# A change to a kernel

A Trainium2 kernel in raw Bass. Each change is traced through the code before it is run; then its result is given, and at the end why.

## The inputs

From the reference program:

~~~python
kernel_name = 'mk_flamingo_gated_d1_seqx_r2_4460f4'
~~~

The reference program's inputs, by name, type and shape:

~~~text
x: float32 [4, 1024, 512]
ctx_1024: float32 [4, 1024, 512]
g_xattn: float32 [1]
g_ffn: float32 [1]
L0_ffn_w_gate: float32 [1536, 512]
L0_ffn_w_up: float32 [1536, 512]
L0_ffn_w_down: float32 [512, 1536]
~~~

## The kernel

This version passes the check below. Parts that the changes do not touch are left out, as marked.

~~~python
from contextlib import ExitStack
import concourse.bass as bass
import numpy as np
from concourse import mybir
ALU = mybir.AluOpType
ACT = mybir.ActivationFunctionType
AX = mybir.AxisListType
F32 = mybir.dt.float32
F16 = mybir.dt.float16
I16 = mybir.dt.int16
U16 = mybir.dt.uint16
B, T, H, NH, HD, I = 4, 1024, 512, 16, 32, 1536
N = B * T
NT = N // 128
OT = I // 128
CC = H // 128
NCH = N // 512
# ... lines 18 to 20 left out
QPOW, KPOW = 2.0 ** -5, 2.0 ** -6
NQ = B * NH // 4
NHALF = 2 * NQ
LEAD = 2
# ... lines 25 to 33 stand in the diff
    for b, steps in enumerate(STAT_STEPS):
        for i, g in enumerate(steps):
            jobs.setdefault(g - 4, []).append(("load", 8 * b + 8 + i))
            jobs.setdefault(g, []).append(("stat", 8 * b + 8 + i))
# ... lines 38 to 40 left out
def gate_weight_jobs():
# ... lines 42 to 44 left out
    for k in range(OT):
# ... lines 46 to 55 left out
    for k in range(OT):
        g, g1, g2 = (8 * k + (8 if k >= first else 0) for first in (3, 2, 1))
# ... lines 58 to 66 left out
def other_weight_jobs():
# ... lines 68 to 70 left out
    for m, u in ((1, 0), (2, 22)):
        for k in range(OT):
# ... lines 73 to 77 left out
        for k in range(OT):
# ... lines 79 to 85 left out
class Step:
    def __init__(self, g):
# ... lines 88 to 111 left out
        if 0 <= p and p + 2 < NQ and w in (0, 2, 6, 8, 10, 14):
            k = (0, 2, 6, 8, 10, 14).index(w)
# ... lines 114 to 128 left out
        last, inside = hf == NHALF - 1, self.inside and hf < NHALF - 1
        self.sum = (hf, s // 2) if last and s % 2 == 1 else (hf, {1: 0, 4: 2, 7: 1}[s]) if inside and s % 3 == 1 else None
# ... lines 131 to 136 left out
        elif last and s in (3, 5, 7):
# ... lines 138 to 155 left out
def all_steps():
# ... lines 157 to 160 left out
    for i, st in enumerate(steps):
# ... lines 162 to 164 left out
    for b, p in enumerate(DEVIATION_GROUPS):
# ... lines 166 to 171 left out
def x_tile(u, lag):
    cp, i = u // OT, u % OT - lag
# ... lines 174 to 185 left out
UNIT = {use: n for n, use in enumerate(UNIT_USES)}
# ... lines 187 to 206 left out
ALL_ORDER = ("w0", "x_row", "w1", "w2", "g_row", "s_row", "h_row", "u_row", "o_row")
BY_TENSOR = ("x_row", "u_row", "o_row")
# ... lines 209 to 214 left out
class Arena:
    def __init__(self, nc):
        self.nc, self.at, self.end = nc, (nc.sbuf_base + 63) // 64 * 64, nc.sbuf_usable_end // 64 * 64
    def __call__(self, name, shape, dt):
        size = int(np.prod(shape[1:])) * {F32: 4, F16: 2, I16: 2, U16: 2}[dt]
        t = self.nc.alloc_sbuf_tensor_at(name, shape, dt, offset=self.at)
        self.at += (size + 63) // 64 * 64
        assert self.at <= self.end, (name, self.at, self.end)
        return t
class Kernel:
    def __init__(self, nc, ctx, x, ctx_in, gx, gf, wg, wu, wd, cos_d, sin_d, id_d, bias_d, out):
# ... lines 226 to 228 left out
        self.xr = x.rearrange("b (i p) c -> b p i c", p=128)
        self.cr = ctx_in.rearrange("b (i p) c -> b p i c", p=128)
        self.x_rows = x.rearrange("b t c -> (b t) c")
        self.out_rows = out.rearrange("b t c -> (b t) c")
# ... lines 233 to 238 stand in the diff
        self.quad = quad = [ctx.enter_context(nc.psum_tensor(f"quad{i}", [128, 1024], F32)) for i in range(4)]
        self.score = [quad[2][:, 0:512], quad[2][:, 512:1024]]
        self.num, self.den = quad[3][:, 0:512], quad[3][:, 512:1024]
        A = Arena(nc)
# ... lines 243 to 247 left out
        self.mv1 = A("mv1", [128, NT, 2], F32)
        self.mv2 = A("mv2", [128, NT, 2], F32)
        self.rs1 = A("rs1", [128, NT], F32)
        self.nm1 = A("nm1", [128, NT], F32)
        self.rs2 = A("rs2", [128, NT], F32)
        self.nwt = [A(f"nwt{i}", [128, 8], F32) for i in range(4)]
        self.ymax = A("ymax", [128, NT], F32)
        self.red = A("red", [128, 12], F32)
        self.spread = A("spread", [128, 32], F32)
        self.column = A("column", [128, 128], F32)
# ... lines 258 to 264 stand in the diff
        self.tops = A("tops", [128, 1], F32)
        self.topq = A("topq", [128, 1], U16)
        start = A.at
        self.cos = A("cos", [128, 8, HD], F32)
# ... lines 269 to 271 left out
        self.reach = A("reach", [128, NT, 2], F32)
# ... lines 273 to 277 left out
        self.bias = nc.alloc_sbuf_tensor_at("bias", [32, T], F32, offset=A.at - 2 * 8192)
# ... lines 279 to 283 left out
        x2s_at = A.at
# ... lines 285 to 296 left out
        x_and_w = A.at
        self.xl = [A(f"xl{i}", [128, H], F32) for i in range(NXL)]
        A.at = x_and_w
# ... lines 300 to 302 left out
        early = A.at
        self.wi = A("wi", [128, 512], I16)
# ... lines 305 to 307 left out
        self.S = [A(f"S{i}", [128, 8, 4, 4, HD], F16) for i in range(2)]
# ... lines 309 to 311 left out
        gq_at = A.end - 2 * OT * N
        self.gq = nc.alloc_sbuf_tensor_at("gq", [128, OT, N], I16, offset=gq_at)
        A.at = early
        self.Wg = [A(f"Wg{i}", [128, CC, I], F16) for i in range(2)]
        self.xf = [A(f"xf{i}", [128, H], F32) for i in range(NXF)]
# ... lines 317 to 322 stand in the diff
        self.Wu = [[A(f"Wu{i}{j}", [128, CC, 128], F16) for j in range(2)] for i in range(2)]
        gt_at = A.at
        self.gt = [A(f"gt{i}", [128, GW], F32) for i in range(NGT)]
        self.sgm = [A(f"sgm{i}", [128, GW], F32) for i in range(NSG)]
        self.sgq = [A(f"sgq{i}", [128, GW], U16) for i in range(NSG)]
        self.ident16 = A("ident16", [128, 128], F16)
        assert A.at <= gq_at
        A.at = gt_at
# ... lines 331 to 348 stand in the diff
        self.d_cg = [sem(f"d_cg{i}") for i in range(4)]
        self.d_xg = [sem(f"d_xg{i}") for i in range(4)]
        self.d_xl = [sem(f"d_xl{i}") for i in range(NXL)]
        self.d_st = [[sem(f"d_st{i}{j}") for j in range(2)] for i in range(2)]
        self.d_crow = [sem(f"d_crow{i}") for i in range(2)]
        self.d_x2s = sem("d_x2s")
        self.d_xl2 = [sem(f"d_xl2{i}") for i in range(2)]
        self.d_acc = [sem(f"d_acc{i}") for i in range(2)]
        self.d_wl = [sem(f"d_wl{i}") for i in range(NWL)]
# ... lines 358 to 368 stand in the diff
        self.pe_score, self.pe_pv, self.pe_den = sem("pe_score"), sem("pe_pv"), sem("pe_den")
        self.pe_tden, self.pe_tnum = sem("pe_tden"), sem("pe_tnum")
        self.pe_prj, self.pe_down, self.pe_all = sem("pe_prj"), sem("pe_down"), sem("pe_all")
        self.a_tg, self.a_bias = sem("a_tg"), sem("a_bias")
# ... lines 373 to 375 left out
        self.a_xhi, self.a_ev, self.a_gq = sem("a_xhi"), sem("a_ev"), sem("a_gq")
        self.a_sig, self.a_top, self.a_uabs = sem("a_sig"), sem("a_top"), sem("a_uabs")
        self.a_pab, self.a_uq, self.a_oh = sem("a_pab"), sem("a_uq"), sem("a_oh")
# ... lines 379 to 384 left out
        self.v_mx, self.v_sgq, self.v_top, self.v_gmax = sem("v_mx"), sem("v_sgq"), sem("v_top"), sem("v_gmax")
        self.v_g2, self.v_q, self.v_pab, self.v_pmax = sem("v_g2"), sem("v_q"), sem("v_pab"), sem("v_pmax")
        self.v_oq, self.v_ol, self.v_out, self.v_all = sem("v_oq"), sem("v_ol"), sem("v_out"), sem("v_all")
# ... lines 388 to 395 left out
    def bank(self, use, half):
        return self.quad[UNIT[use] % 2][:, 512 * half:512 * half + 512]
# ... lines 398 to 411 left out
    def turned_x(self, i):
        return self.quad[i][:, :].rearrange("c (j t) -> c j t", t=128)
    def all_bank(self, name):
        return self.quad[2 if name == "x_row" else 0][:, 0:128]
# ... lines 416 to 431 left out
def columns(p):
    return p // 4, slice(128 * (p % 4), 128 * (p % 4) + 128)
QS = {n: k for k, n in enumerate(
    ("sx", "rx", "fg", "fu", "gv", "sg", "gr", "rg", "f2", "g2v", "s2", "g2r", "r2",
     "uv", "su", "ur", "ru", "fo", "ov", "so", "orr", "ro", "fin"))}
Q_OPS = ("x_row", "x_s", "x_r", "fg", "fu",
         "g_row", "g_v", "g_s", "g_r0", "g_r", "f2", "s_row",
         "h_row", "h_v", "h_s", "h_r0", "h_r",
# ... lines 440 to 461 stand in the diff
    if ch + 1 == NCH or ch == 0 and i > 0:
        return range(0)
    return range(OT, 2 * OT) if ch == 0 else range(OT * (ch + 1) + 3 * i, OT * (ch + 1) + 3 * i + 3)
def sync_program(e, K):
# ... lines 466 to 480 left out
        tile, sem, _ = K.x_row_buffer(n)
        e.dma_start(tile[:, :], K.x_rows[128 * n:128 * n + 128, :]).then_inc(sem, 16)
    def load_stack(p, w, half):
# ... lines 484 to 493 left out
        rows = slice(4 * half, 4 * half + 4)
        dst = (K.QA, K.KA)[w][p % 2][:, rows, :, :].rearrange("c i h t -> c (i h) t")
        e.dma_start_transpose(dst, K.S[w][:, rows, :, :, :].rearrange("t i h n d -> t (i h n d)")).then_inc(K.d_st[w][half], 16)
# ... lines 497 to 514 left out
    def store_weight(m, n):
        for i in range(2):
            src = K.wh[n % 2][i][:, :]
            if m < 2:
                dst = K.wt_d[m][i][128 * n:128 * n + 128, :]
            else:
                dst = K.wt_d[m][i][128 * (n // 3):128 * (n // 3) + 128, 512 * (n % 3):512 * (n % 3) + 512]
# ... lines 522 to 527 left out
            e.dma_start(dst, src).then_inc(K.d_wh[n % 2][i], 16)
    def load_x(n):
        if n >= NXF:
# ... lines 531 to 537 stand in the diff
    e.dma_start(K.cos[:, :, :], K.cos_d).then_inc(K.d_cs, 16)
    e.dma_start(K.sin[:, :, :], K.sin_d).then_inc(K.d_cs, 16)
    for n in range(4):
# ... lines 541 to 555 left out
    for st in STEPS:
# ... lines 557 to 572 left out
        if st.ffn_loads:
# ... lines 574 to 582 left out
            for n in range(NXF):
# ... lines 584 to 591 left out
                load_weight(*job[1:])
            if job[0] == "wstore":
                store_weight(*job[1:])
    def store_projection(n, dst_d):
        ot, cp = n
        k = (12 * cp + ot) if dst_d is K.gate_d else 48 + 4 * ot + cp
        e.wait_ge(K.a_ev, k + 1)
        e.dma_start(dst_d[ot, cp, :, :], K.ev[k % NEV][:, :]).then_inc(K.d_ev[k % NEV], 16)
    def load_wu(ot):
        if ot == 0:
            e.wait_ge(K.pe_prj, 36)
            for h in range(2):
                for i in range(2):
                    e.wait_ge(K.d_wh[h][i], 16 * 12)
        if ot >= 2:
            e.wait_ge(K.pe_prj, 48 + 4 * (ot - 2) + 4)
# ... lines 608 to 612 left out
    for cp in range(4):
        for ot in range(OT):
# ... lines 615 to 621 left out
            store_projection((ot, cp), K.gate_d)
# ... lines 623 to 626 left out
    def load_gate(n):
        cp, ot = n % 4, n // 4
        k = 12 * cp + ot
# ... lines 630 to 636 stand in the diff
            for h in range(2):
                for i in range(2):
# ... lines 639 to 644 stand in the diff
        if ot + 1 < OT:
# ... lines 646 to 702 stand in the diff
        e.wait_ge(K.d_out[k], 16 * len(range(k, NT, NXR)))
def tensor_program(e, K):
    ident = K.ident[:, :]
# ... lines 706 to 746 left out
    before = None
    for st in STEPS:
# ... lines 749 to 772 left out
        if st.out is not None:
            hf = st.out
            for half, src, sem, done in ((0, K.denT, K.a_den, K.pe_tden), (1, K.numT, K.a_num, K.pe_tnum)):
# ... lines 776 to 778 left out
                for i in range(4):
                    mm = e.transpose(ps[:, 128 * i:128 * i + 128], src[:, 128 * i:128 * i + 128], ident)
# ... lines 781 to 783 left out
        before = st
    def project(k, W, cp, h):
        z = k % 4
        c0 = 1024 * cp + 512 * h
        if h == 0 and k >= 4:
            e.wait_ge(K.a_ev, k - 3)
        if k < 48 and k % OT == 0:
            for j in range(NXS):
                e.wait_ge(K.d_xt[j], 16 * (c0 // 512) + 16)
# ... lines 793 to 799 stand in the diff
        e.transpose(K.all_bank(name), K.column[:, :], ident).then_inc(K.pe_all, 1)
    def warm(W, count):
        for n in range(count):
            e.matmul(K.quad[3][:, 0:512], W[:, 0, 0:128], W[:, 1, 0:512], start=True, stop=True)
# ... lines 804 to 809 left out
    for i, n in enumerate(BY_PE):
# ... lines 811 to 813 left out
        for j in range(2 * CC):
            mm = e.matmul(K.quad[i][:, 128 * j:128 * j + 128], K.xs[n % NXS][:, 128 * j:128 * j + 128], K.ident16[:, :], start=True, stop=True)
        mm.then_inc(K.pe_turn, 1)
    warm(K.Wg[0], 4)
    gate_tiles = [(cp, ot) for cp in range(4) for ot in range(OT)]
    halves = [(t, h) for h in range(2) for t in gate_tiles[:4]] + [(t, h) for t in gate_tiles[4:] for h in range(2)]
    for (cp, ot), h in halves:
        project(12 * cp + ot, lambda part, c: K.Wg[part][:, c, 128 * ot:128 * ot + 128], cp, h)
    for ot in range(OT):
        e.wait_ge(K.d_Wu[ot % 2], 32 * (ot // 2) + 32)
# ... lines 824 to 830 stand in the diff
    warm(K.Wd[0], 12)
    def down(ch, i, ot):
        n = 4 * ch + i
        k, z = ch % 2, n % 8
        ps = K.quad[z // 2][:, 512 * (z % 2):512 * (z % 2) + 512]
        sl = slice(128 * i, 128 * i + 128)
# ... lines 837 to 844 stand in the diff
    for ot in range(OT):
        for i in range(4):
            down(0, i, ot)
    for ch in range(1, NCH):
        for i in range(4):
            for ot in range(OT):
                down(ch, i, ot)
def scalar_program(e, K):
    def normalize(p, first, last):
        b = p // 4
        for i in range(first, last):
# ... lines 856 to 866 left out
            e.activation(K.xn[:, i, :], K.xg[p % 4][:, i, :], ACT.Identity, scale=K.rs1[:, n:n + 1], bias=K.nm1[:, n:n + 1]).then_inc(K.a_xn, 1)
    def key_bias(p):
# ... lines 869 to 875 left out
        e.activation(K.S[1][:, :, :, 3, 0:4], K.biasT[:, :, :, 4 * g:4 * g + 4].rearrange("t i n h -> t i h n"), ACT.Copy).then_inc(K.a_kb, 1)
    def high_part(p, w, half):
# ... lines 878 to 886 left out
        rows = slice(4 * half, 4 * half + 4)
        src = K.t1[w][:, rows, :].rearrange("t i (h d) -> t (i h) d", d=HD).unsqueeze(2).to_broadcast([128, 16, 2, HD])
        dst = K.S[w][:, rows, :, :, :].rearrange("t i h n d -> t (i h) n d")
        dst = dst[:, :, 0:3:2, :] if w else dst[:, :, 0:2, :]
        e.activation(dst, src, ACT.Copy).then_inc(K.a_hi, 1)
    def copy_part(p, w, half):
# ... lines 893 to 895 left out
        e.activation(K.bank(use, 0), K.t1[w][:, 4 * half:4 * half + 4, :].rearrange("t i c -> t (i c)"), ACT.Copy).then_inc(K.a_cp, 1)
    def exponent(hf, kt, h):
# ... lines 898 to 910 left out
        e.activation(K.Pb[pb][:, h, :], K.score[h % 2], ACT.Exp, scale=SCALE / (QPOW * KPOW)).then_inc(K.a_exp, 1)
    def high_weight(m, n, src):
# ... lines 913 to 915 left out
        e.activation(K.wh[n % 2][0][:, :], src, ACT.Copy).then_inc(K.a_wh, 1)
    e.wait_ge(K.pe_bias, 1)
    e.activation(K.biasT[:, :, 0:2, :], K.score[0][:, 0:256].rearrange("t (i n h) -> t i n h", n=2, h=16), ACT.Copy).then_inc(K.a_bias, 1)
# ... lines 919 to 927 left out
    for st in STEPS:
# ... lines 929 to 931 left out
        if st.num_out is not None:
# ... lines 933 to 938 left out
            e.activation(K.numT[:, :], K.num, ACT.Copy, scale=K.tg[:, 0:1]).then_inc(K.a_num, 1)
        if st.den_out is not None:
# ... lines 941 to 944 left out
            e.activation(K.denT[:, :], K.den, ACT.Copy).then_inc(K.a_den, 1)
# ... lines 946 to 954 left out
        for job in st.side:
            if job[0] == "whigh":
                high_weight(*job[1:], K.wq[job[2] % NWQ][:, :])
            if job[0] == "wround":
# ... lines 959 to 962 left out
                e.activation(K.wi[:, :], K.wl[k % 3][:, :], ACT.Copy).then_inc(K.a_wi, 1)
            if job[0] == "wrounded":
                m, k = job[1:]
                e.wait_ge(K.a_wi, 2 * k + 1)
                e.activation(K.wl[k % 3][:, :], K.wi[:, :], ACT.Copy).then_inc(K.a_wi, 1)
            if job[0] == "wnorm_1":
                e.wait_ge(K.v_all, ALL_NO["w0"])
                e.activation(K.wmx[:, 2:3], K.wmx[:, 1:2], ACT.Copy, scale=1.0 / 256.0).then_inc(K.a_wn, 1)
            if job[0] == "wnorm_3":
                e.wait_ge(K.v_wsc, 4)
                e.activation(K.wsc[:, :], K.wsc[:, :], ACT.Copy, scale=K.wmx[:, 3:4]).then_inc(K.a_wn, 1)
        for p, i in st.norm:
            normalize(p, i, i + 1)
    def high_x(n):
# ... lines 977 to 979 left out
        e.activation(K.xs[n % NXS][:, 0:H], K.xf[n % NXF][:, :], ACT.Copy, bias=-MAGIC).then_inc(K.a_xhi, 1)
    def evict(k):
        e.wait_ge(K.pe_prj, k + 1)
        if k >= NEV:
            e.wait_ge(K.v_mx, mx_no(k - NEV))
            e.wait_ge(K.d_ev[k % NEV], 16 * (k // NEV))
        e.activation(K.ev[k % NEV][:, :], K.quad[k % 4][:, :], ACT.Copy).then_inc(K.a_ev, 1)
    e.activation(K.ident16[:, :], K.ident[:, :], ACT.Copy).then_inc(K.a_id, 1)
    e.wait_ge(K.d_x2s, 16 * NQ)
    for n in range(8):
        if n == 4:
            e.wait_ge(K.pe_turn, 1)
            e.activation(K.x_columns(BY_PE[0]), K.turned_x(0), ACT.Copy).then_inc(K.d_xt[BY_PE[0]], 16)
        high_x(n)
    for cp in range(4):
        for ot in range(OT):
            evict(12 * cp + ot)
# ... lines 997 to 1001 left out
    sg, rg, ru = K.scalar(QS["sg"]), K.scalar(QS["rg"]), K.scalar(QS["ru"])
    def view(n):
        return K.gq[:, n // 4, GW * (n % 4):GW * (n % 4) + GW]
    def sigmoid(n, i):
        if i >= NSG:
# ... lines 1007 to 1020 stand in the diff
                    if n == 1:
                        e.wait_ge(K.v_all, ALL_NO["s_row"])
                        e.activation(K.top[:, :], K.red[:, 11:12], ACT.Copy, scale=rg).then_inc(K.a_top, 1)
# ... lines 1024 to 1062 stand in the diff
        if ch >= 2 and ot == 0:
            e.wait_ge(K.pe_down, 4 * (ch - 2) + 4)
        e.activation(K.oh[ch % 2][:, ot, :], K.oq[n % 2][:, :], ACT.Copy).then_inc(K.a_oh, 1)
    quantize_up(0)
    for n in range(len(TODO)):
        if n + 1 < len(TODO):
            quantize_up(n + 1)
        high_o(n)
def vector_program(e, K):
    def row_stats(m):
        tile, sem, count = K.x_row_buffer(m)
# ... lines 1074 to 1077 left out
    def row_max(hm, u):
# ... lines 1079 to 1086 left out
        e.tensor_reduce(cm[:, col:col + 1], K.quad[UNIT["max", hm, u] % 2][:, :], AX.X, ALU.max).then_inc(K.v_max, 1)
# ... lines 1088 to 1093 left out
    def low_part(p, w, half):
        rows = slice(4 * half, 4 * half + 4)
# ... lines 1096 to 1098 left out
        dst = K.S[w][:, rows, :, :, :].rearrange("t i h n d -> t (i h) n d")
        src = K.t1[w][:, rows, :].rearrange("t i (h d) -> t (i h) d", d=HD)
        if p > 0:
            e.wait_ge(K.a_cp, part_no(p - 1, w, half))
# ... lines 1103 to 1109 stand in the diff
    for i in range(2):
        e.memset(K.cm[i][:, :], 0.0).then_inc(K.v_cm, 1)
    e.memset(K.S[0][:, :, :, 3, :], QPOW * KPOW).then_inc(K.v_aux, 1)
    e.memset(K.S[1][:, :, :, 3, :], -1.0).then_inc(K.v_aux, 1)
# ... lines 1114 to 1118 left out
    def first_rotation(src, t1, rows, base):
        n = rows.stop - rows.start
        v = src[:, rows, :].rearrange("p i (h d) -> p i h d", d=HD)
# ... lines 1122 to 1139 left out
    first_rotation(K.cg[1], K.t1[1], slice(0, 8), 0)
    e.wait_ge(K.a_xn, 4)
    first_rotation(K.xn, K.t1[0], slice(0, 4), 4)
# ... lines 1143 to 1146 left out
    def everywhere(out, column, name):
        if name in BY_TENSOR:
            e.tensor_reduce(K.column[:, :], column.to_broadcast([128, 128]).unsqueeze(2), AX.X, ALU.max).then_inc(K.v_all, 1)
            e.wait_ge(K.pe_all, BY_TENSOR.index(name) + 1)
            e.tensor_reduce(out, K.all_bank(name), AX.X, ALU.max).then_inc(K.v_all, 1)
            return
        n = ALL_NO[name] - 9
        e.tensor_reduce(K.spread[:, :], column.to_broadcast([128, 32]).unsqueeze(2), AX.X, ALU.max).then_inc(K.v_all, 1)
# ... lines 1155 to 1158 left out
        for i in range(4):
            e.tensor_reduce(out[32 * i:32 * i + 32, :], K.turned[:, :], AX.X, ALU.max).then_inc(K.v_all, 1)
    def weight_now(job):
        what, m = job[:2]
        wm = K.wmx
        if what == "wmax":
# ... lines 1165 to 1169 left out
            e.tensor_reduce(K.wsc[:, 16 * k:16 * k + 16], K.wl[z][:, :].rearrange("p (b e) -> p b e", e=32), AX.X, ALU.max,
                            apply_absolute_value=True).then_inc(K.v_wmax, 1)
        elif what == "wscale" and m > 0:
# ... lines 1173 to 1176 left out
            e.tensor_reduce(wm[:, 4 * m:4 * m + 1], K.wsc[:, :], AX.X, ALU.max).then_inc(K.v_wsc, 1)
        elif what == "wscale_r":
            e.wait_ge(K.g_wsc, 2)
            e.tensor_reduce(K.wsc[:, :], K.wpair[:, :, :], AX.X, ALU.max).then_inc(K.v_wsc, 1)
        elif what == "wscale_i":
            e.wait_ge(K.v_wsc, 1)
            e.reciprocal(K.wrc[:, :], K.wsc[:, :]).then_inc(K.v_wsc, 1)
            e.tensor_reduce(wm[:, 0:1], K.wsc[:, :], AX.X, ALU.max).then_inc(K.v_wsc, 1)
# ... lines 1185 to 1197 left out
    def low_weight(m, k, src):
# ... lines 1199 to 1202 left out
        e.tensor_tensor(K.wh[h][1][:, :], src, K.wh[h][0][:, :], ALU.subtract).then_inc(K.v_wl, 1)
# ... lines 1204 to 1211 left out
    def aggregate(b):
# ... lines 1213 to 1215 left out
        e.tensor_reduce(K.ya[b][0], K.rmx[:, :, :], AX.X, ALU.max).then_inc(K.v_mv2, 1)
        e.tensor_reduce(K.ya[b][1], K.rmn[:, :, :], AX.X, ALU.min).then_inc(K.v_mv2, 1)
    def stats_no(p):
        return 12 * p + 12
    for st in STEPS:
# ... lines 1221 to 1250 left out
        if st.ffn_loads:
            for n in range(NXF):
# ... lines 1253 to 1258 left out
        if st.sum is not None and st.hf == NHALF - 1:
            n = st.sum[1]
# ... lines 1261 to 1263 left out
        if st.stats is not None:
            p, qc, part = st.stats
            g, c = p % 4, slice(4 * qc, 4 * qc + 4)
# ... lines 1267 to 1273 left out
            else:
                o, op = (K.rmx, ALU.max) if part == 1 else (K.rmn, ALU.min)
                e.tensor_reduce(o[:, c, g], K.x2s[:, c, :], AX.X, op).then_inc(K.v_st2, 1)
# ... lines 1277 to 1281 left out
    sc = {n: K.scalar(k) for n, k in QS.items()}
    def global_max(src, name):
        k = 2 * ("x_row", "g_row", "h_row", "u_row", "o_row", "s_row").index(name)
        e.tensor_reduce(K.red[:, k:k + 1], src, AX.X, ALU.max).then_inc(K.v_q, 1)
        e.wait_ge(K.v_q, Q_NO[name])
        everywhere(K.red[:, k + 1:k + 2], K.red[:, k:k + 1], name)
        e.wait_ge(K.v_all, ALL_NO[name])
        return K.red[:, k + 1:k + 2]
    def quant_scale(b, f, names, ops):
        v, s, r0, r = (sc[n] for n in names)
# ... lines 1292 to 1298 left out
    c = slice(8 * (B - 1), 8 * B)
# ... lines 1300 to 1304 left out
    e.tensor_reduce(K.mxt[:, 0:NT], K.reach[:, :, :], AX.X, ALU.max).then_inc(K.v_ymax, 1)
    e.wait_ge(K.v_ymax, 1)
    e.wait_ge(K.g_r2, r2_no(B - 1))
    e.tensor_tensor(K.ymax[:, :], K.mxt[:, 0:NT], K.rs2[:, :], ALU.mult).then_inc(K.v_ymax, 1)
    e.wait_ge(K.v_ymax, 2)
    b0 = global_max(K.ymax[:, :], "x_row")
    e.tensor_scalar(sc["sx"], b0, 1.0 / QMAX, 1e-12, ALU.mult, ALU.max).then_inc(K.v_q, 1)
    e.wait_ge(K.v_q, Q_NO["x_s"])
    e.reciprocal(sc["rx"], sc["sx"]).then_inc(K.v_q, 1)
    e.tensor_tensor(sc["fg"], sc["sx"], K.wmx[:, 2:3], ALU.mult).then_inc(K.v_q, 1)
    def quant_x(n):
# ... lines 1316 to 1318 left out
        e.tensor_scalar(K.xf[n % NXF][:, :], K.xf[n % NXF][:, :], sc["rx"], MAGIC, ALU.mult, ALU.add).then_inc(K.v_xq, 1)
    def low_x(n):
# ... lines 1321 to 1324 left out
        e.scalar_tensor_tensor(xs[:, H:2 * H], K.xf[n % NXF][:, :], MAGIC, xs[:, 0:H], ALU.subtract, ALU.subtract).then_inc(K.v_xlo, 1)
    def largest(k, col):
        e.wait_ge(K.a_ev, k + 1)
        e.tensor_reduce(K.mxt[:, col:col + 1], K.ev[k % NEV][:, :], AX.X, ALU.max, apply_absolute_value=True).then_inc(K.v_mx, 1)
    def highest(k, col):
        e.tensor_reduce(K.mxs[:, col:col + 1], K.ev[k % NEV][:, :], AX.X, ALU.max).then_inc(K.v_mx, 1)
# ... lines 1331 to 1338 left out
    for cp in range(4):
        for ot in range(OT):
            u = 12 * cp + ot
            largest(u, 4 * ot + cp)
# ... lines 1343 to 1351 left out
                elif job[0] == "wround":
                    round_weight(*job[1:])
                else:
                    weight_now(job)
# ... lines 1356 to 1362 stand in the diff
    global_max(K.mxs[:, :], "s_row")
    def view(n):
        return K.gq[:, n // 4, GW * (n % 4):GW * (n % 4) + GW]
    def round_sigmoid(n, i):
        e.wait_ge(K.a_sig, i + 1)
        e.tensor_scalar(K.sgq[n % NSG][:, :], K.sgm[n % NSG][:, :], 65536.0, 65535.0, ALU.mult, ALU.min).then_inc(K.v_sgq, 1)
# ... lines 1369 to 1378 stand in the diff
                    round_sigmoid(n, n)
                    e.wait_ge(K.v_sgq, n + 1)
                    e.tensor_tensor_reduce(out=K.sgm[k][:, :], in0=view(n), in1=K.sgq[k][:, :], scale=-1.0, scalar=0.0, op0=ALU.mult,
                                           op1=ALU.max, accum_out=K.mxg[:, n:n + 1]).then_inc(K.v_gmax, 1)
                else:
                    if n == 48:
# ... lines 1385 to 1389 left out
                        e.wait_ge(K.v_gmax, 48)
                        b2 = global_max(K.mxg[:, :], "h_row")
                        e.wait_ge(K.v_q, Q_NO["f2"])
# ... lines 1393 to 1423 stand in the diff
    quant_scale(bo, sc["fo"], ("ov", "so", "orr", "ro"), ("o_v", "o_s", "o_r0"))
    e.tensor_scalar(sc["fin"], sc["so"], K.wmx[:, 10:11], K.tg[:, 1:2], ALU.mult, ALU.mult).then_inc(K.v_q, 1)
    e.wait_ge(K.v_q, Q_NO["fin"])
    def make_oq(n):
        ch, ot = TODO[n]
        e.wait_ge(K.a_uq, n + 1)
# ... lines 1430 to 1436 stand in the diff
        e.tensor_tensor(K.ol[ch % 2][:, ot, :], K.oq[n % 2][:, :], K.oh[ch % 2][:, ot, :], ALU.subtract).then_inc(K.v_ol, 1)
    def make_o(n):
        if n == 0:
            make_oq(0)
        if n + 1 < len(TODO):
            make_oq(n + 1)
        low_o(n)
    for n in range(OT):
        make_o(n)
    for ch in range(NCH):
        for i in range(4):
            m = 4 * ch + i
            for n in operands_beside(ch, i):
                make_o(n)
            z = m % 8
            ps = K.quad[z // 2][:, 512 * (z % 2):512 * (z % 2) + 512]
            xr = K.xr2[m % NXR][:, :]
            e.wait_ge(K.pe_down, m + 1)
            e.wait_ge(K.d_xr[m % NXR], 16 * (m // NXR) + 16)
            e.scalar_tensor_tensor(xr, ps, sc["fin"], xr, ALU.mult, ALU.add).then_inc(K.v_out, 1)
def gpsimd_program(e, K):
    cb = K.cos[:, :, :].unsqueeze(2).to_broadcast([128, 8, 4, HD])
    sb = K.sin[:, :, :].unsqueeze(2).to_broadcast([128, 8, 4, HD])
    def rope(p, w, part):
        src = K.cg[(p + 1) % 4] if w else K.xn
        v = src[:, :, :].rearrange("p i (h d) -> p i h d", d=HD)
# ... lines 1463 to 1511 left out
    def deviation_1(first, last, base):
        c = slice(first, last)
        w = [t[:, 0:last - first] for t in K.nwt]
        if base == 0:
            e.wait_ge(K.g_half, 6)
        if first == 20:
            e.wait_ge(K.g_r2, R2)
        e.wait_ge(K.v_mv1, last)
        deviation(K.nwt, K.mv1[:, c, 1], K.rs1[:, c], K.g_r1, base)
        step_of(K.rs1[:, c], K.rs1[:, c], K.twice[:, 0:last - first], ALU.mult, K.g_r1, base + 8)
        step_of(w[0], K.mv1[:, c, 0], K.rs1[:, c], ALU.mult, K.g_r1, base + 9)
        step_of(K.nm1[:, c], w[0], K.minus[:, 0:last - first], ALU.mult, K.g_r1, base + 10)
    def deviation_2(b):
        c = slice(8 * b, 8 * b + 8)
# ... lines 1526 to 1531 left out
    def weight(job):
# ... lines 1533 to 1544 left out
        elif job[0] == "wscaled":
            m, k = job[1:]
            blk = K.wl[K.w_buffer(m, 12 + k)[0]][:, :].rearrange("p (b e) -> p b e", e=32)
            scale = K.wsc[:, 16 * k:16 * k + 16].unsqueeze(2).to_broadcast([128, 16, 32])
# ... lines 1549 to 1561 left out
            e.tensor_tensor(K.wq[k % NWQ][:, :].rearrange("p (b e) -> p b e", e=32), blk, scale, ALU.mult).then_inc(K.g_wq, 1)
# ... lines 1563 to 1568 left out
    def second_queries():
        rows = slice(4, 8)
# ... lines 1571 to 1584 left out
    for st in STEPS:
# ... lines 1586 to 1605 left out
        if st.sum is not None and st.hf < NHALF - 1:
            hf, n = st.sum
# ... lines 1608 to 1611 left out
    for half in range(2):
        c = slice(8 * (B - 1) + 4 * half, 8 * (B - 1) + 4 * half + 4)
# ... lines 1614 to 1620 left out
        K = Kernel(nc, ctx, x, ctx_in, gx, gf, wg, wu, wd, cos_d, sin_d, id_d, bias_d, out)
# ... lines 1622 to 1638 left out
def constants():
# ... lines 1640 to 1647 left out
    part = lambda a: (a.astype(np.float32).view(np.uint32) & np.uint32(0xFFFFF000)).view(np.float32)
# ... lines 1649 to 1652 left out
def kernel(**inputs):
# ... lines 1654 to 1660 left out
    for name, a in {**given, **constants()}.items():
        arrays[f"in_{name}_dram"] = a
        args.append(nc.dram_tensor(f"in_{name}_dram", a.shape, _mybir.dt.from_np(a.dtype), kind="ExternalInput").ap())
    args.append(nc.dram_tensor("out_0_dram", (B, T, H), _mybir.dt.float32, kind="ExternalOutput").ap())
# ... lines 1665 to 1667 left out
~~~

## The check

Each version is built for the chip and then run in the instruction-level simulator with its race detector on. The run must end, and the outputs must be finite and agree with the reference within bounds. A version can fail by a data race, a semaphore race, a deadlock, NaN or inf, wrong values, a read of memory that it has not written, or a refusal by the build. The simulator fills memory that was never written with NaN and refuses most reads of bytes that still belong to an earlier tile.

## Change 1, to the kernel above

~~~diff
--- before.py
+++ after.py
@@ -25,9 +25,9 @@
 NXL, NWL, NWQ, NP = 7, 4, 2, 6
 NXF, NXS, NEV, GW = 8, 4, 3, 1024
 NGT, NSG = 3, 2
-NUF, NUQ, NXR = 4, 3, 3
-LATE = 8
-NUA, NPA, AHEAD = 6, 12, 6
+NUW, NUD, NUQ, NXR = 4, 5, 3, 3
+LATE = 4
+NUA = 4
 STAT_STEPS = ((2, 3, 10, 11, 18, 19, 26, 27), tuple(range(35, 99, 8)), tuple(range(99, 163, 8)))
 def layer_norm_jobs():
     jobs = {}
@@ -233,6 +233,7 @@
         self.x2_d = nc.dram_tensor("x2_scratch", (N, H), F32).ap()
         self.x2r = self.x2_d.rearrange("(b i p) c -> b p i c", b=B, p=128)
         self.gate_d = nc.dram_tensor("gate_scratch", (OT, N // GW, 128, GW), F32).ap()
+        self.gated_d = nc.dram_tensor("gated_scratch", (OT, N // GW, 128, GW), I16).ap()
         self.up_d = nc.dram_tensor("up_scratch", (OT, N // GW, 128, GW), F32).ap()
         self.wt_d = [[nc.dram_tensor(f"wt{m}{j}_scratch", shape, F16).ap() for j in range(2)]
                      for m, shape in enumerate(((I, H), (I, H), (H, I)))]
@@ -258,7 +259,7 @@
         self.turned = A("turned", [32, 128], F32)
         self.qs = A("qs", [128, 24], F32)
         self.wmx = A("wmx", [128, 12], F32)
-        self.mxt = A("mxt", [128, 48], F32)
+        self.mxt = A("mxt", [128, 49], F32)
         self.mxs = A("mxs", [128, 48], F32)
         self.mxg = A("mxg", [128, 49], F32)
         self.top = A("top", [128, 1], I16)
@@ -317,6 +318,7 @@
         self.xs = [A(f"xs{i}", [128, 2 * H], F16) for i in range(NXS)]
         A.at = start
         self.x_hl = A("x_hl", [128, 2 * CC, N], F16)
+        ev_at = A.at
         self.ev = [A(f"ev{i}", [128, GW], F32) for i in range(NEV)]
         after_x = A.at
         assert after_x <= gq_at <= early
@@ -331,18 +333,23 @@
         self.Wd = [A(f"Wd{i}", [128, OT, H], F16) for i in range(2)]
         assert A.at <= gq_at
         A.at = start
-        self.uf = [A(f"uf{i}", [128, GW], F32) for i in range(NUF)]
-        self.uq = [A(f"uq{i}", [128, GW], I16) for i in range(NUQ)]
         self.oh = [A(f"oh{i}", [128, OT, 512], F16) for i in range(2)]
         self.ol = [A(f"ol{i}", [128, OT, 512], F16) for i in range(2)]
+        self.uq = [A(f"uq{i}", [128, 512], I16) for i in range(NUQ)]
         self.oq = [A(f"oq{i}", [128, 512], I16) for i in range(2)]
         self.xr2 = [A(f"xr2{i}", [128, H], F32) for i in range(NXR)]
+        assert A.at <= ev_at
+        A.at = ev_at
+        self.ud = [A(f"ud{i}", [128, 512], F32) for i in range(NUD)]
+        self.gd = [A(f"gd{i}", [128, 512], I16) for i in range(NUD)]
         assert A.at <= gt_at
+        in_words = nc.alloc_sbuf_tensor_at("x_words", [128, 2 * CC, N // 2], F32, offset=start)
+        in_shorts = nc.alloc_sbuf_tensor_at("x_shorts", [128, 2 * CC, N], I16, offset=start)
+        self.uw = [in_words[:, 4 * (i % 2):4 * (i % 2) + 4, 512 * (i // 2):512 * (i // 2) + 512] for i in range(NUW)]
+        self.uqa = [in_shorts[:, 2 * i:2 * i + 2, 2048:3072] for i in range(NUA)]
+        self.prt = [in_words[:, 4 * i:4 * i + 4, 1536:2048] for i in range(2)]
         A.at = x2s_at
         self.wl.append(A("wl3", [128, 512], F32))
-        self.prt = [self.ol[1][:, 4 * i:4 * i + 4, :].rearrange("p a n -> p (a n)").bitcast(F32) for i in range(2)]
-        self.pab = [t[:, 2 * i:2 * i + 2, :].rearrange("p a n -> p (a n)").bitcast(I16) for t in (self.ol[0], self.oh[1]) for i in range(NPA // 2)]
-        self.uqa = [self.oh[0][:, 2 * i:2 * i + 2, :].rearrange("p a n -> p (a n)").bitcast(I16) for i in range(NUA)]
         def sem(name):
             return ctx.enter_context(nc.semaphore(name))
         self.d_id, self.d_g, self.d_cs, self.d_bias = sem("d_id"), sem("d_g"), sem("d_cs"), sem("d_bias")
@@ -358,11 +365,11 @@
         self.d_wh = [[sem(f"d_wh{i}{j}") for j in range(2)] for i in range(2)]
         self.d_Wg, self.d_Wd = sem("d_Wg"), sem("d_Wd")
         self.d_Wu = [sem(f"d_Wu{i}") for i in range(2)]
-        self.d_xf = [sem(f"d_xf{i}") for i in range(NXF)]
+        self.d_rows = [sem(f"d_rows{i}") for i in range(NXF)]
         self.d_xt = [sem(f"d_xt{i}") for i in range(NXS)]
         self.d_ev = [sem(f"d_ev{i}") for i in range(NEV)]
-        self.d_gt = [sem(f"d_gt{i}") for i in range(NGT)]
-        self.d_uf = [sem(f"d_uf{i}") for i in range(NUF)]
+        self.d_gate = [sem(f"d_gate{i}") for i in range(NGT)]
+        self.d_uw = [sem(f"d_uw{i}") for i in range(NUW)]
         self.d_xr = [sem(f"d_xr{i}") for i in range(NXR)]
         self.d_out = [sem(f"d_out{i}") for i in range(NXR)]
         self.pe_bias, self.pe_max = sem("pe_bias"), sem("pe_max")
@@ -440,22 +447,28 @@
          "u_row", "u_v", "u_s", "u_r0", "u_r",
          "o_row", "fo", "o_v", "o_s", "o_r0", "o_r", "fin")
 Q_NO = {n: k + 1 for k, n in enumerate(Q_OPS)}
+GATED = (45, 46, 47) + tuple(range(45))
 def gate_plan():
     plan, done = [], 0
     for step in range(1, 49):
-        until = 48 * step // 25 if step <= 25 else 48 + (48 - LATE) * min(step - 25, 21) // 21
+        until = 2 * min(step, 46)
         plan.append(range(done, until))
         done = until
     assert done == 96 - LATE
     return plan
 GATE_PLAN = gate_plan()
-PAB_ON_ACT = [n % 4 != 3 for n in range(48)]
+def stored_in(step):
+    return [n - 48 for n in GATE_PLAN[step - 1] if n >= 48] if step > 0 else []
+def signless_in(step):
+    first, last = [max(0, min(2 * (u - 26), 38) + max(0, 2 * (u - 45))) for u in (step - 1, step)]
+    return range(first, last)
+SIGNLESS = signless_in(47).stop
+UNITS = [(45,), (46,), (47,)] + [(2 * j, 2 * j + 1) for j in range(22)] + [(44,)]
+NU = len(UNITS)
 def mx_no(k):
     return 2 * k + 2 if k < 48 else 49 + k
-def pab_no(n):
-    return sum(PAB_ON_ACT[i] == PAB_ON_ACT[n] for i in range(n + 1))
-def g2_tail():
-    return range(48 - LATE, 50 - LATE), {2 * i + 1: 50 - LATE + i for i in range(LATE - 2)}
+def gate_sem_no(n):
+    return 16 * (48 // NGT) + 16 * (n // NGT) + 16
 BY_PE = (2, 3)
 TODO = [(ch, ot) for ch in range(NCH) for ot in range(OT)]
 def operands_beside(ch, i):
@@ -531,7 +544,7 @@
             e.wait_ge(K.v_xlo, n - NXF + 1)
         if n % 8 == 0:
             e.wait_ge(K.d_x2s, 64 * (n // 8) + 64)
-        e.dma_start(K.xf[n % NXF][:, :], K.x2_d[128 * n:128 * n + 128, :]).then_inc(K.d_xf[n % NXF], 16)
+        e.dma_start(K.xf[n % NXF][:, :], K.x2_d[128 * n:128 * n + 128, :]).then_inc(K.d_rows[n % NXF], 16)
     def turn_x(n):
         e.wait_ge(K.v_xlo, n + 1)
         e.dma_start_transpose(K.x_hl[:, :, 128 * n:128 * n + 128], K.xs[n % NXS][:, :]).then_inc(K.d_xt[n % NXS], 16)
@@ -630,7 +643,7 @@
         e.wait_ge(K.d_ev[k % NEV], 16 * (k // NEV + 1))
         if n >= NGT:
             e.wait_ge(K.a_gq, n - NGT + 1)
-        e.dma_start(K.gt[n % NGT][:, :], K.gate_d[ot, cp, :, :]).then_inc(K.d_gt[n % NGT], 16)
+        e.dma_start(K.gt[n % NGT][:, :], K.gate_d[ot, cp, :, :]).then_inc(K.d_gate[n % NGT], 16)
     def load_wd(part, j):
         if part == j == 0:
             e.wait_ge(K.a_gq, 48)
@@ -639,6 +652,31 @@
                     e.wait_ge(K.d_wh[h][i], 16 * 18)
         rows = slice(128 * j, 128 * j + 128)
         e.dma_start_transpose(K.Wd[part][:, :, rows], K.wt_d[2][part][rows, :]).then_inc(K.d_Wd, 16)
+    def store_gated(n):
+        t = GATED[n]
+        if n >= NGT:
+            e.wait_ge(K.d_gate[n % NGT], gate_sem_no(n - NGT))
+        e.wait_ge(K.v_g2, n + 1)
+        e.dma_start(K.gated_d[t // 4, t % 4, :, :], K.gq[:, t // 4, GW * (t % 4):GW * (t % 4) + GW]).then_inc(K.d_gate[n % NGT], 16)
+    def load_product(j):
+        i = j + 3
+        if j < NUW:
+            e.wait_ge(K.pe_prj, 93 + j // 2)
+        else:
+            e.wait_ge(K.a_uabs, i - NUW + 1)
+        for k, t in enumerate(UNITS[i]):
+            n = 48 + t
+            e.wait_ge(K.d_ev[n % NEV], 16 * (n // NEV + 1))
+            dst = K.uw[j % NUW][:, 2 * k:2 * k + 2, :]
+            e.dma_start(dst, K.up_d[t // 4, t % 4, :, :].rearrange("p (a w) -> p a w", w=512)).then_inc(K.d_uw[j % NUW], 16)
+    def load_o(n):
+        ch, ot = TODO[n]
+        if n >= NUD:
+            e.wait_ge(K.a_uq, n - NUD + 1)
+            e.wait_ge(K.v_oq, n - NUD + 1)
+        c = 512 * (ch % 2)
+        e.dma_start(K.ud[n % NUD][:, :], K.up_d[ot, ch // 2, :, c:c + 512]).then_inc(K.d_rows[n % NUD], 16)
+        e.dma_start(K.gd[n % NUD][:, :], K.gated_d[ot, ch // 2, :, c:c + 512]).then_inc(K.d_rows[n % NUD], 16)
     load_gate(0)
     load_gate(1)
     for ot in range(OT):
@@ -646,57 +684,47 @@
             load_wu(ot + 1)
         for cp in range(4):
             store_projection((ot, cp), K.up_d)
+            if ot == OT - 1 and cp < 2:
+                load_product(2 * cp)
+                load_product(2 * cp + 1)
             for n in GATE_PLAN[4 * ot + cp]:
                 if n + 2 < 48:
                     load_gate(n + 2)
+            for n in stored_in(4 * ot + cp):
+                store_gated(n)
             if cp == 1 and ot >= 8:
                 load_wd(0, ot - 8)
-    uf_uses = [0]
-    def load_up(ot, cp, sl, w):
-        n = uf_uses[0]
-        uf_uses[0] += 1
-        if n >= NUF:
-            if n - NUF < 48:
-                e.wait_ge(K.a_uabs, n - NUF + 1)
-            else:
-                e.wait_ge(K.a_uq, n - NUF - 48 + 1)
-        e.dma_start(K.uf[n % NUF][:, 0:w], K.up_d[ot, cp, :, sl]).then_inc(K.d_uf[n % NUF], 16)
-    def load_product(n):
-        load_up(n // 4, n % 4, slice(0, GW), GW)
-    def load_o(n):
-        ch, ot = TODO[n]
-        load_up(ot, ch // 2, slice(512 * (ch % 2), 512 * (ch % 2) + 512), 512)
     def load_xr(n):
         if n >= NXR:
             e.wait_ge(K.d_out[n % NXR], 16 * (n // NXR))
         e.dma_start(K.xr2[n % NXR][:, :], K.x2_d[128 * n:128 * n + 128, :]).then_inc(K.d_xr[n % NXR], 16)
+    for n in stored_in(47) + stored_in(48):
+        store_gated(n)
+    for j in range(NUW, NU - 3):
+        load_product(j)
+        if j == NUW + 1:
+            for n in range(48 - LATE, 48):
+                store_gated(n)
+        if j in (8, 11, 14, 17):
+            load_wd(1, j // 3 - 2)
     for k in range(NEV):
         e.wait_ge(K.d_ev[k], 16 * 32)
-    e.wait_ge(K.pe_prj, 96)
-    for n in range(NUF - 1):
-        load_product(n)
-    for n in range(48):
-        if n + NUF - 1 < 48:
-            load_product(n + NUF - 1)
-        if n in (24, 29, 34, 39):
-            if n == 24:
-                e.wait_ge(K.v_g2, 48)
-            load_wd(1, n // 5 - 4)
-    for n in range(NUF - 1):
+    for k in range(NGT):
+        e.wait_ge(K.d_gate[k], gate_sem_no(47))
+    for n in range(NUD):
         load_o(n)
+    e.wait_ge(K.v_pmax, NU)
     load_xr(0)
     for n in range(OT):
-        if n == 0:
-            load_o(NUF - 1)
-        load_o(n + NUF)
+        load_o(n + NUD)
     for ch in range(NCH):
         for i in range(4):
             m = 4 * ch + i
             if m + 1 < NT:
                 load_xr(m + 1)
             for n in operands_beside(ch, i):
-                if n + NUF < len(TODO):
-                    load_o(n + NUF)
+                if n + NUD < len(TODO):
+                    load_o(n + NUD)
             e.wait_ge(K.v_out, m + 1)
             e.dma_start(K.out_rows[128 * m:128 * m + 128, :], K.xr2[m % NXR][:, :]).then_inc(K.d_out[m % NXR], 16)
     for k in range(NXR):
@@ -793,7 +821,7 @@
         terms = [(0, c, c) for c in range(CC)] + [(0, c, CC + c) for c in range(CC)] + [(1, c, c) for c in range(CC)]
         for n, (part, c, x) in enumerate(terms):
             mm = e.matmul(K.quad[z][:, 512 * h:512 * h + 512], W(part, c), K.x_hl[:, x, c0:c0 + 512], start=n == 0, stop=n == 11)
-        if h == 1:
+        if h == 1 or k == 95:
             mm.then_inc(K.pe_prj, 1)
     def turn_column(name):
         e.wait_ge(K.v_all, ALL_NO[name] - 1)
@@ -824,7 +852,7 @@
         for cp in range(4):
             for h in range(2):
                 project(48 + 4 * ot + cp, lambda part, c: K.Wu[ot % 2][part][:, c, :], cp, h)
-    e.wait_ge(K.a_ev, 96)
+    e.wait_ge(K.a_ev, 97)
     turn_column("u_row")
     e.wait_ge(K.d_Wd, 128)
     turn_column("o_row")
@@ -837,8 +865,10 @@
         if n >= 8 and ot == 0:
             e.wait_ge(K.v_out, n - 7)
         if i == 0:
-            e.wait_ge(K.v_ol, OT * ch + ot + 1)
+            e.wait_ge(K.a_oh, OT * ch + ot + 1)
         for m, (o, r) in enumerate(((K.oh, 0), (K.ol, 0), (K.oh, 1))):
+            if i == 0 and m == 1:
+                e.wait_ge(K.v_ol, OT * ch + ot + 1)
             mm = e.matmul(ps, o[k][:, ot, sl], K.Wd[r][:, ot, :], start=ot == m == 0, stop=ot == OT - 1 and m == 2)
         if ot == OT - 1:
             mm.then_inc(K.pe_down, 1)
@@ -1007,14 +1037,28 @@
             e.wait_ge(K.v_sgq, i - NSG + 1)
             if i - NSG < 48:
                 e.wait_ge(K.v_gmax, i - NSG + 1)
-        e.activation(K.sgm[n % NSG][:, :], view(n), ACT.Sigmoid, scale=sg).then_inc(K.a_sig, 1)
+        e.activation(K.sgm[i % NSG][:, :], view(n), ACT.Sigmoid, scale=sg).then_inc(K.a_sig, 1)
+    def evict_last():
+        k = 95
+        e.wait_ge(K.v_mx, mx_no(k - NEV))
+        e.wait_ge(K.d_ev[k % NEV], 16 * (k // NEV))
+        e.wait_ge(K.pe_prj, 96)
+        e.activation(K.ev[k % NEV][:, 0:512], K.quad[k % 4][:, 0:512], ACT.Copy).then_inc(K.a_ev, 1)
+        e.wait_ge(K.pe_prj, 97)
+        e.activation(K.ev[k % NEV][:, 512:1024], K.quad[k % 4][:, 512:1024], ACT.Copy).then_inc(K.a_ev, 1)
+    def signless(n):
+        e.wait_ge(K.d_gate[n % NGT], gate_sem_no(n))
+        e.activation(view(GATED[n]), view(GATED[n]), ACT.Abs).then_inc(K.a_pab, 1)
     e.wait_ge(K.v_q, Q_NO["g_r"])
     for ot in range(OT):
         for cp in range(4):
-            evict(48 + 4 * ot + cp)
+            if (ot, cp) == (OT - 1, 3):
+                evict_last()
+            else:
+                evict(48 + 4 * ot + cp)
             for n in GATE_PLAN[4 * ot + cp]:
                 if n < 48:
-                    e.wait_ge(K.d_gt[n % NGT], 16 * (n // NGT) + 16)
+                    e.wait_ge(K.d_gate[n % NGT], 16 * (n // NGT) + 16)
                     e.activation(view(n), K.gt[n % NGT][:, :], ACT.Copy, scale=rg).then_inc(K.a_gq, 1)
                     e.wait_ge(K.a_gq, n + 1)
                     sigmoid(n, n)
@@ -1024,39 +1068,42 @@
                         e.wait_ge(K.a_top, 1)
                         e.activation(K.tops[:, :], K.top[:, :], ACT.Sigmoid, scale=sg).then_inc(K.a_top, 1)
                 else:
-                    sigmoid(n - 48, n)
-    def gate_abs(n):
-        if PAB_ON_ACT[n]:
-            e.wait_ge(K.v_g2, n + 1)
-            if n >= NPA:
-                e.wait_ge(K.v_pmax, n - NPA + 1)
-            e.activation(K.pab[n % NPA], view(n), ACT.Abs).then_inc(K.a_pab, 1)
-    first, beside = g2_tail()
-    for n in first:
-        sigmoid(n, 48 + n)
-    e.wait_ge(K.pe_prj, 96)
-    for n in range(AHEAD):
-        gate_abs(n)
+                    sigmoid(GATED[n - 48], n)
+            for n in signless_in(4 * ot + cp):
+                signless(n)
+    def up_abs(i):
+        width = len(UNITS[i])
+        if i < 3:
+            src = K.ev[(48 + UNITS[i][0]) % NEV][:, :].rearrange("p (a w) -> p a w", w=GW)
+        else:
+            e.wait_ge(K.d_uw[(i - 3) % NUW], 32 * ((i - 3) // NUW) + 16 * width)
+            src = K.uw[(i - 3) % NUW][:, 0:2 * width, :].rearrange("p (b a) w -> p b a w", a=2)
+        if i >= NUA:
+            e.wait_ge(K.v_pmax, i - NUA + 1)
+        dst = K.uqa[i % NUA][:, 0:width, :]
+        if i >= 3:
+            dst = dst.rearrange("p b (a w) -> p b a w", w=512)
+        e.activation(dst, src, ACT.Abs, scale=ru).then_inc(K.a_uabs, 1)
+    late = [(GATED[n], 48 + n) for n in range(48 - LATE, 48)]
+    sigmoid(*late[0])
+    sigmoid(*late[1])
+    e.wait_ge(K.pe_prj, 97)
+    for n in range(SIGNLESS, 48 - LATE):
+        signless(n)
     e.wait_ge(K.v_q, Q_NO["u_r"])
-    uf_uses = 0
-    for n in range(48):
-        e.wait_ge(K.d_uf[uf_uses % NUF], 16 * (uf_uses // NUF) + 16)
-        if n >= NUA:
-            e.wait_ge(K.v_pmax, n - NUA + 1)
-        e.activation(K.uqa[n % NUA], K.uf[uf_uses % NUF][:, :], ACT.Abs, scale=ru).then_inc(K.a_uabs, 1)
-        uf_uses += 1
-        if n in beside:
-            sigmoid(beside[n], 48 + beside[n])
-        if n + AHEAD < 48:
-            gate_abs(n + AHEAD)
+    for i in range(NU):
+        up_abs(i)
+        if i < 2:
+            sigmoid(*late[2 + i])
+        if 5 < i < 6 + LATE:
+            signless(48 - LATE + i - 6)
     def quantize_up(n):
-        u = 48 + n
-        e.wait_ge(K.d_uf[u % NUF], 16 * (u // NUF) + 16)
+        e.wait_ge(K.d_rows[n % NUD], 16 * (NT // NXF) + 32 * (n // NUD) + 32)
         if n >= NUQ:
             e.wait_ge(K.v_oq, n - NUQ + 1)
         else:
-            e.wait_ge(K.v_pmax, 48)
-        e.activation(K.uq[n % NUQ][:, 0:512], K.uf[u % NUF][:, 0:512], ACT.Copy, scale=ru).then_inc(K.a_uq, 1)
+            e.wait_ge(K.v_pmax, NU)
+        e.activation(K.uq[n % NUQ][:, :], K.ud[n % NUD][:, :], ACT.Copy, scale=ru).then_inc(K.a_uq, 1)
     def high_o(n):
         ch, ot = TODO[n]
         e.wait_ge(K.v_oq, n + 1)
@@ -1103,7 +1150,7 @@
             src = K.bank(("part", p, w, half), 0).rearrange("t (g d) -> t g d", d=HD)
         e.scalar_tensor_tensor(dst[:, :, 2 - w, :], src, 1.0, dst[:, :, 0, :], ALU.mult, ALU.subtract).then_inc(K.v_lo, 1)
     def centre_x(n):
-        e.wait_ge(K.d_xf[n % NXF], 16 * (n // NXF) + 16)
+        e.wait_ge(K.d_rows[n % NXF], 16 * (n // NXF) + 16)
         if n % 8 == 0:
             e.wait_ge(K.g_r2, r2_no(n // 8))
         e.tensor_scalar(K.xf[n % NXF][:, :], K.xf[n % NXF][:, :], K.mv2[:, n, 0:1], K.rs2[:, n:n + 1], ALU.subtract, ALU.mult).then_inc(K.v_xc, 1)
@@ -1356,7 +1403,7 @@
     e.wait_ge(K.v_wsc, wsc_no(1, 6))
     e.tensor_tensor(sc["fu"], sc["sx"], K.wmx[:, 6:7], ALU.mult).then_inc(K.v_q, 1)
     e.wait_ge(K.v_mx, mx_no(47))
-    bg = global_max(K.mxt[:, :], "g_row")
+    bg = global_max(K.mxt[:, 0:48], "g_row")
     e.wait_ge(K.v_q, Q_NO["fu"])
     quant_scale(bg, sc["fg"], ("gv", "sg", "gr", "rg"), ("g_v", "g_s", "g_r0"))
     e.tensor_scalar(sc["f2"], sc["sg"], 1.0 / 65536.0, None, ALU.mult).then_inc(K.v_q, 1)
@@ -1369,10 +1416,18 @@
     def gated(n):
         round_sigmoid(n, 48 + n)
         e.wait_ge(K.v_sgq, 48 + n + 1)
-        e.scalar_tensor_tensor(view(n), K.sgq[n % NSG][:, :], sc["r2"], view(n), ALU.mult, ALU.mult).then_inc(K.v_g2, 1)
+        e.scalar_tensor_tensor(view(GATED[n]), K.sgq[n % NSG][:, :], sc["r2"], view(GATED[n]), ALU.mult, ALU.mult).then_inc(K.v_g2, 1)
+    def largest_of_last():
+        ev = K.ev[95 % NEV]
+        for h in range(2):
+            e.wait_ge(K.a_ev, 96 + h)
+            e.tensor_reduce(K.mxt[:, 47 + h:48 + h], ev[:, 512 * h:512 * h + 512], AX.X, ALU.max, apply_absolute_value=True).then_inc(K.v_mx, 1)
     for ot in range(OT):
         for cp in range(4):
-            largest(48 + 4 * ot + cp, 4 * ot + cp)
+            if (ot, cp) == (OT - 1, 3):
+                largest_of_last()
+            else:
+                largest(48 + 4 * ot + cp, 4 * ot + cp)
             for n in GATE_PLAN[4 * ot + cp]:
                 if n < 48:
                     k = n % NSG
@@ -1393,31 +1448,24 @@
                         quant_scale(b2, sc["f2"], ("g2v", "s2", "g2r", "r2"), ("h_v", "h_s", "h_r0"))
                         e.wait_ge(K.v_q, Q_NO["h_r"])
                     gated(n - 48)
-    e.wait_ge(K.v_mx, mx_no(95))
+    e.wait_ge(K.v_mx, mx_no(95) + 1)
     bu = global_max(K.mxt[:, :], "u_row")
     quant_scale(bu, sc["fu"], ("uv", "su", "ur", "ru"), ("u_v", "u_s", "u_r0"))
-    first, beside = g2_tail()
-    for n in first:
+    for n in range(48 - LATE, 48):
         gated(n)
-    for n in range(48):
-        z = n % NPA
-        if n in beside:
-            gated(beside[n])
-        if PAB_ON_ACT[n]:
-            e.wait_ge(K.a_pab, pab_no(n))
-        else:
-            e.wait_ge(K.v_g2, n + 1)
-            if n >= NPA:
-                e.wait_ge(K.v_pmax, n - NPA + 1)
-            e.scalar_tensor_tensor(K.pab[z], view(n), -1.0, view(n), ALU.mult, ALU.max).then_inc(K.v_pab, 1)
-            e.wait_ge(K.v_pab, pab_no(n))
-        e.wait_ge(K.a_uabs, n + 1)
-        if n >= 2:
-            e.wait_ge(K.v_pmax, n - 1)
-        e.tensor_tensor_reduce(out=K.prt[n % 2], in0=K.uqa[n % NUA], in1=K.pab[z], scale=1.0, scalar=0.0, op0=ALU.mult,
-                               op1=ALU.max, accum_out=K.mxt[:, n:n + 1]).then_inc(K.v_pmax, 1)
-    e.wait_ge(K.v_pmax, 48)
-    bo = global_max(K.mxt[:, :], "o_row")
+    for i, unit in enumerate(UNITS):
+        t, width = unit[0], len(unit)
+        e.wait_ge(K.a_uabs, i + 1)
+        e.wait_ge(K.a_pab, GATED.index(unit[-1]) + 1)
+        if i >= 2:
+            e.wait_ge(K.v_pmax, i - 1)
+        u = K.uqa[i % NUA][:, 0:width, :].rearrange("p b (a w) -> p b a w", w=512)
+        g = K.gq[:, t // 4, GW * (t % 4):GW * (t % 4) + GW * width].rearrange("p (b a w) -> p b a w", a=2, w=512)
+        out = K.prt[i % 2][:, 0:2 * width, :].rearrange("p (b a) w -> p b a w", a=2)
+        e.tensor_tensor_reduce(out=out, in0=u, in1=g, scale=1.0, scalar=0.0, op0=ALU.mult, op1=ALU.max,
+                               accum_out=K.mxt[:, i:i + 1]).then_inc(K.v_pmax, 1)
+    e.wait_ge(K.v_pmax, NU)
+    bo = global_max(K.mxt[:, 0:NU], "o_row")
     e.wait_ge(K.v_q, Q_NO["u_s"])
     e.tensor_tensor(sc["fo"], sc["s2"], sc["su"], ALU.mult).then_inc(K.v_q, 1)
     e.wait_ge(K.v_q, Q_NO["fo"])
@@ -1430,7 +1478,7 @@
         if n >= 2:
             e.wait_ge(K.a_oh, n - 1)
             e.wait_ge(K.v_ol, n - 1)
-        e.scalar_tensor_tensor(K.oq[n % 2][:, :], K.uq[n % NUQ][:, 0:512], sc["ro"], K.gq[:, ot, 512 * ch:512 * ch + 512], ALU.mult, ALU.mult).then_inc(K.v_oq, 1)
+        e.scalar_tensor_tensor(K.oq[n % 2][:, :], K.uq[n % NUQ][:, :], sc["ro"], K.gd[n % NUD][:, :], ALU.mult, ALU.mult).then_inc(K.v_oq, 1)
     def low_o(n):
         ch, ot = TODO[n]
         e.wait_ge(K.a_oh, n + 1)
~~~

### Trace

1. Hunks in order.
- Constants: NUF, NPA and AHEAD go; NUW=4, NUD=5, LATE=4, NUA=4.
- DRAM `gated_d` is added; `mxt` grows to 49 columns.
- Arena: `ud` and `gd` start at `ev_at`; `uw`, `uqa` and `prt` become views over `x_hl`.
- Semaphores: `d_xf` becomes `d_rows` (shared with `load_o`), `d_gt` becomes `d_gate` (shared with gated stores), `d_uf` becomes `d_uw`.
- Plans: `GATED`, `gate_plan`, `stored_in`, `signless_in`, `UNITS`.
- Sync: `store_gated`, `load_product`, `load_o`, and their new order.
- PE: k=95 increments `pe_prj` after each half; the `a_ev` wait becomes 97; `down` waits `a_oh`, then `v_ol`.
- ACT: `evict_last`, `signless`, `up_abs`, new `quantize_up`.
- DVE: `largest_of_last`, gated order, unit loop, `oq` reads `gd`.

2. Plans. `until = 2 * min(step, 46)` gives 48 at step 24 and 92 at step 46, so the assert 96-4 holds. Step 25 holds 48, 49; steps 47 and 48 are empty. `signless_in(27)` is 0,1; (45) is 36,37; (46) is 38,39; (47) is 40,41, so SIGNLESS is 42. NU = 3+22+1 = 26. These close.

3. `d_gate` counts. Loads give each slot 16 trips, 256. Store n raises slot n%3 to 256+16*(n//3)+16. Can store 0 overlap load 45 on slot 0? `e.wait_ge(K.v_g2, n + 1)` follows `e.wait_ge(K.v_gmax, 48)`, which follows every gate conversion and its `d_gate` wait, so load 45 has landed. For n>=3 the sync queue first waits for store n-3. Closed.

4. `signless(n)` rewrites gq in place. Could it overtake the store that reads the signed tile? `e.wait_ge(K.d_gate[n % NGT], gate_sem_no(n))` needs that store's full count. ACT trip 27 wants stores 0 and 1, issued in sync trip 25, which needs `a_ev` 74 and `v_g2` 2, available after ACT trip 25. Trip 47 wants 40, 41, issued in sync trip 45. No cycle.

5. Sigmoid slots. `sgm[i % NSG]` with i=48+index agrees with `round_sigmoid(n, 48 + n)` reading `sgm[n % NSG]`, since 48 is even. Reuse at i=48 waits `v_sgq` 47 and `v_gmax` 47. Closed.

6. The split last projection. k=95 has z=3. PE increments `pe_prj` to 96 after half 0 and to 97 after half 1. ACT runs 95 ordinary evictions (`a_ev`=95), then `evict_last`: after `pe_prj` 96 it writes `ev[2][:, 0:512]` and raises `a_ev` to 96; after `pe_prj` 97 it writes `ev[2][:, 512:1024]` and raises it to 97. The halves are separate 2 KiB banks, so PE filling the second while ACT reads the first is not a bank conflict.
Which consumers of `ev[2]` know about 97? PE's `turn_column` waits 97. `largest_of_last` waits 96 for columns 0:512 and 97 for 512:1024. `up_abs(2)` follows `u_r`, hence 97.

7. The remaining consumer is the store to DRAM, which no hunk touches:
`e.wait_ge(K.a_ev, k + 1)`
`e.dma_start(dst_d[ot, cp, :, :], K.ev[k % NEV][:, :]).then_inc(K.d_ev[k % NEV], 16)`.
For (ot, cp)=(11, 3) into `up_d`, k = 48+44+3 = 95, so the wait is `a_ev` >= 96. That value is met by the first half alone, yet the DMA reads all 1024 columns of `ev[2]`. Does anything earlier on the sync queue imply 97? Trip 46 waits `a_ev` 95 and then `v_g2` 44 for stores 42 and 43, which come from sigmoids 90 and 91 in ACT trip 45. `load_product(0..3)` waits `pe_prj` 93 and 94. `load_wd(0, 3)` adds no wait. Trip 47 itself has only the `a_ev` wait (`load_wu` is not called at ot=11). None reaches the second half.

8. Is the second write ordered against that DMA from the other side? Before it, ACT waits `mx_no(92)`, `d_ev[2]` at 16*31 = 496 (the store of k=92) and `pe_prj` 97. The store of k=95 raises `d_ev[2]` to 512, which ACT does not await there. So the ACT write of columns 512:1024 and the DMA read of the same SBUF bytes are unordered. The DMA may write into `up_d[11, 3]` the previous tile's columns, and `load_o` later consumes them for ch 7. The `d_ev` wait of 512 afterwards covers only DMA completion and does not repair it. Finding: a race on SBUF, independent of scheduling luck, since no semaphore edge exists.

9. Remaining reuse of `x_hl`. `uw[0]`, `uw[1]` cover tokens 0 to 1023 and wait `pe_prj` 93 (k=92, cp 0 done); `uw[2]`, `uw[3]` cover 1024 to 2047 and wait 94. `uqa` covers 2048 to 3071, `prt` 3072 to 4095, both after `e.wait_ge(K.pe_prj, 97)` on ACT. Closed.

10. `ud`/`gd` take 5*2048 + 5*1024 = 15360 bytes against 12288 for `ev`. The build keeps them below `gt_at` by the assert. By the time `load_o(0)` is issued, sync has passed `load_product(22)`, waiting `a_uabs` 22, which follows `u_r` and so the end of projection. The `ev` and `Wu` readers are finished. `gated_d` is fully stored by the loop over `gate_sem_no(47)`. Closed.

11. Late part, for deadlock. ACT issues sigmoids 92, 93, then waits `u_r`; DVE computes `u_r` and then gates 44 and 45; ACT's sigmoids 94 and 95 after `up_abs(0)` and `up_abs(1)` wait `v_sgq` 93 and 94. `up_abs(4)` waits `v_pmax` 1, which needs gates 44 to 47 only. Stores 44 to 47 follow `load_product(5)`, waiting `a_uabs` 5; ACT needs store 44 only after `up_abs(6)`. No cycle.

12. `d_rows` starts `load_o` at 64 = 16*4 after four x trips and climbs 32 per slot; `quantize_up` waits 64+32*(n//5)+32. Reuse waits `a_uq` and `v_oq`. `down` waits `a_oh` before the `oh` products and `v_ol` before `ol`. `oh`, `ol` and `uq` overlay `x_hl` after `v_pmax` NU. Closed.

13. Weighing: everything traced closes except the store of projection 95. It waits `a_ev` 96 while ACT's second half, raising 97, is still to come, and the DMA reads both halves. A detector that looks at ordering should report this on any schedule, before output values are compared. Stale values in `up_d` could follow as a second symptom. The forecast is a data race between the DMA read of `ev[2][:, 512:1024]` and the ACT write there.

Verdict before the run: it fails with a data race (chance of passing: 4 in 100).

### Result

The version failed with a data race.

~~~text
RaceCondition: Single-core race (core 0)
READ(ev2_163) without proper synchronization with prior op WRITE(ev2_163) which is Activation instruction #1733, but this READ is only synchronized with Activation instructions through #1732. The current op is SDMA packets on HWDGE queue of SP (qSPDynamicHW) engines 0,1,2,3,4,5,6,7,8,9,10,11,12,13,14,15 (#613 on engine 0).
Prior Instruction I-20763 : ACT Activation wait:S[pe_prj]>=97 out=[dt.float32@ev2_163_set+512:[[1024, 128], [1, 512]]] in=[dt.float32@quad3_set+512:[[1024, 128], [1, 512]], 0, 1, 0] func=ActivationFunctionType.Copy  update:S[a_ev]++1
Current Instruction I-1664 :  SP DMACopy wait:S[a_ev]>=96 out=[dt.float32@up_scratch_set+6160384:[[1024, 128], [1, 1024]]] in=[dt.float32@ev2_163_set:[[1024, 128], [1, 1024]]] queue=qSPDynamicHW mode=Copy oob_is_err=True cce_op=AluOpType.bypass single_packet=False ant_dge_precooked=True  update:S[d_ev2]+=16
~~~

## Trying a fix

Steps 7 and 8 found this fault. The SP copy at `a_ev` >= 96 is the store of projection 95; Activation #1733 writes columns 512:1024 of `ev[2]` after `pe_prj` 97, and the copy is ordered only through #1732. That store must wait for `a_ev` 97.

~~~diff
--- before.py
+++ after.py
@@ -609,5 +609,5 @@
         ot, cp = n
         k = (12 * cp + ot) if dst_d is K.gate_d else 48 + 4 * ot + cp
-        e.wait_ge(K.a_ev, k + 1)
+        e.wait_ge(K.a_ev, 97 if k == 95 else k + 1)
         e.dma_start(dst_d[ot, cp, :, :], K.ev[k % NEV][:, :]).then_inc(K.d_ev[k % NEV], 16)
     def load_wu(ot):
~~~

At 97 both halves of the last eviction are complete, so the copy of all 1024 columns is ordered after both writes. No deadlock should follow: the second half needs `pe_prj` 97, `v_mx` 141 and the earlier store of projection 92, none of which waits for this copy. The other waits on `a_ev` keep their counts. The main risk is a second fault hidden by this early stop, in the overlaid buffers or the late stores, though the printed waits appear to close these. Chance of passing: 87 in 100.

The patched version passed the check.

The run confirms the cure: with 97 for k = 95 the version passes, and no second fault showed in the simulator; the patched version was not run on a chip. The patch adds no more order than one full-width store needs. It keeps the split eviction and leaves the waits of the other 95 stores alone. PE's wait for 97 and `largest_of_last` already reach the halves that they need.

## Why change 1 failed

The rule is in the code and the message: a reader must be ordered after the last write of the bytes that it reads, here by a wait that counts that write's increment. In the passing kernel `k + 1` was enough for every store, because `evict` wrote both halves in one activation that raised `a_ev` once.

A chip could be harmed too: per the Trainium skill's DMA page the semaphore wait happens on the issuing sequencer and DMA engines do not wait. The DMA can carry old columns of `ev[2]` to `up_d` (values not run).

The trace in hindsight. Steps 7 and 8 decided it, and their counts hold when recounted, 16*31 = 496 and the later 512 among them.

Step 11 is false in "needs gates 44 to 47 only": `v_pmax` 1 also needs `a_uabs` 1 and `a_pab` 1. Both come before `up_abs(4)` on ACT, so its conclusion of no cycle stands.

The patched version passed with no other change, so under the simulator the closures in steps 3 to 5 and 9 to 12 (in-place `signless`, overlays of `x_hl`, the late part) stand. The stale values forecast as a second symptom were not run.

To carry over. When one producer instruction is split into two that each raise the semaphore, recount the wait of every consumer of that buffer, including the DMA stores whose lines the diff leaves alone.
